# A change to a kernel

A Trainium2 kernel in raw Bass. Each change is traced through the code before it is run; then its result is given, and at the end why.

## The inputs

From the reference program:

~~~python
kernel_name = 'mk_conv_preact_d1_conv_nchw128_r2_94fca1'
~~~

The reference program's inputs, by name, type and shape:

~~~text
x: float32 [4, 64, 128, 128]
L0_conv_w_qkv: float32 [192, 64]
L0_conv_b_qkv: float32 [192]
L0_conv_w_dw: float32 [192, 1, 3, 3]
L0_conv_b_dw: float32 [192]
L0_conv_temperature: float32 [4, 1, 1]
L0_conv_w_mlp: float32 [64, 64]
L0_conv_b_mlp: float32 [64]
L0_conv_w_proj: float32 [64, 64]
L0_conv_b_proj: float32 [64]
~~~

## The kernel

This version passes the check below.

~~~python
from contextlib import ExitStack
import numpy as np
import concourse.bass as bass
from concourse import mybir
ALU = mybir.AluOpType
ACT = mybir.ActivationFunctionType
F32 = mybir.dt.float32
AX_X = mybir.AxisListType.X
B, C, H, W = 4, 64, 128, 128
HEADS, WS = 4, 8
HW = WS * WS
QKV = 3 * C
P = 2 * C
PAIRS = B // 2
TAPS = 9
EPS = 1e-5
BAND = 2 * WS
BANDS = H // BAND
CHUNKS = PAIRS * BANDS
COLS = W // WS
HALF = C // 2
NW = 4 * COLS
BATCH = 4
BATCHES = COLS // BATCH
STEPS = CHUNKS * BATCHES
PATCH = WS + 2
NPATCH = PATCH * PATCH
EDGES = 9
K = NPATCH + EDGES
FIXED = 3
WIDE = 2 * BATCH
STAT_ROWS = 512 // W
STATS = H // STAT_ROWS
SPLIT = 16
EDGE_CHUNKS = (1, BANDS - 1, BANDS, BANDS + 1, CHUNKS - 1)
NEG = -3.0e38
TAP_ROWS = 32
PX = 4
def units():
    order = [("build", n) for n in range(HW // PX)] + [("mean", 0), ("var", 0)]
    order += [("mix", 0, g) for g in range(COLS)] + [("dw", 0, v) for v in range(3 * HALF // SPLIT)]
    for i in range(STEPS):
        order += fillers(i)
    return {name: at for at, name in enumerate(order)}
def fillers(i):
    n, a = i // BATCHES + 1, i % BATCHES
    if n == CHUNKS:
        return []
    if a < 2:
        fill = [("mix", n, g) for g in range(8 * a, 8 * a + 8)]
    else:
        fill = [("dw", n, v) for v in range(3 * (a - 2), 3 * (a - 2) + 3)]
    if (n, a) == (BANDS - 1, 1):
        fill += [("mean", 1)]
    if (n, a) == (BANDS - 1, 2):
        fill += [("var", 1)]
    return fill
def build(nc, x, taps, hot, edges, weights, out):
    with ExitStack() as ctx:
        def sb(name, shape, dt=F32):
            return ctx.enter_context(nc.sbuf_tensor(name, shape, dt))
        def psum(name, shape):
            return ctx.enter_context(nc.psum_tensor(name, shape, F32))
        def sem(name):
            return ctx.enter_context(nc.semaphore(name))
        z = sb("z", [P, QKV, NW])
        dw = sb("dw", [P, QKV, HW])
        qkv = sb("qkv", [P, 2, 3, NW, HALF])
        staged = sb("staged", [P, 2, BAND, W])
        T = sb("T", [P, BAND + 2, W + 2])
        patches = sb("patches", [P, 2, COLS, NPATCH])
        seen = sb("seen", [P, 2, BAND // 2, W])
        scores = sb("scores", [P, WIDE, C])
        probs_t = sb("probs_t", [P, WIDE, C])
        v_t = sb("v_t", [P, BATCH * P])
        gate = sb("gate", [P, BATCH * P])
        mixed = sb("mixed", [P, 2, WS, BATCH * WS])
        neg_max = sb("neg_max", [P, WIDE])
        total = sb("total", [P, WIDE])
        inv_total = sb("inv_total", [P, WIDE])
        stats = sb("stats", [P, STATS, 6])
        mean_var = sb("mean_var", [P, 2])
        small = sb("small", [P, 8])
        zeros = sb("zeros", [P, 2 * (BAND + 2)])
        norm = sb("norm", [P, PAIRS, 2])
        sizes = (P, 2 * HW, 2 * P, QKV, C, HW, 1)
        consts = sb("consts", [P, sum(sizes)])
        at = [sum(sizes[:n]) for n in range(len(sizes) + 1)]
        group_mean, mlp_one, proj, w1, other_head, b_mlp, b_proj = (
            consts[:, at[n]:at[n + 1]] for n in range(len(sizes)))
        tap_w = sb("tap_w", [P, 3, QKV])
        hot_b = z[0:TAP_ROWS].rearrange("p c w -> p (c w)")[:, 0:HW * K].rearrange("p (x k) -> p x k", k=K)
        loaded = qkv[:].rearrange("p a k w c -> p (a k w c)").rearrange("p (r w) -> p r w", w=W)
        first = [loaded[:, n * BAND:(n + 1) * BAND] for n in range(6)] + [staged[:, n] for n in range(2)]
        work = [psum("work0", [P, 2, 512]), psum("work1", [P, 2, 512])]
        both_ps = psum("both_ps", [P, 2, 512])
        by_head = both_ps[:].rearrange("p h (g k) -> p h g k", g=BATCH)
        mix_ps = both_ps[:, 0]
        score_ps = psum("score_ps", [P, 2, 512])
        x_in = [sem(f"x_in{n}") for n in range(BANDS)]
        consts_in = sem("consts_in")
        taps_in = sem("taps_in")
        edges_in = sem("edges_in")
        t_in = sem("t_in")
        seen_in = [sem("seen_in0"), sem("seen_in1")]
        staged_in = [sem("staged_in0"), sem("staged_in1")]
        stored = [sem("stored0"), sem("stored1")]
        zeroed = sem("zeroed")
        taps_ready = sem("taps_ready")
        full = [sem("full0"), sem("full1")]
        free = [sem("free0"), sem("free1")]
        chain = sem("chain")
        first_copied = sem("first_copied")
        aggregated = sem("aggregated")
        centred = sem("centred")
        deviated = sem("deviated")
        seen_done = sem("seen_done")
        patches_ready = sem("patches_ready")
        scores_done = sem("scores_done")
        both_done = sem("both_done")
        mix_done = sem("mix_done")
        proj_done = sem("proj_done")
        masked = sem("masked")
        max_ready = sem("max_ready")
        shifted = sem("shifted")
        exp_ready = sem("exp_ready")
        total_ready = sem("total_ready")
        inv_ready = sem("inv_ready")
        probs_ready = sem("probs_ready")
        probs_t_ready = sem("probs_t_ready")
        v_t_ready = sem("v_t_ready")
        gate_biased = sem("gate_biased")
        gate_ready = sem("gate_ready")
        table_loaded = sem("table_loaded")
        mixed_ready = sem("mixed_ready")
        out_ready = sem("out_ready")
        number = units()
        halves = x.rearrange("(j b) c h w -> j (b c) h w", j=PAIRS)
        bands = out.rearrange("(j b) c h w -> j (b c) h w", j=PAIRS)
        def wait_full(engine, unit):
            engine.wait_ge(full[number[unit] % 2], number[unit] // 2 + 1)
        def wait_free(engine, unit):
            engine.wait_ge(free[number[unit] % 2], number[unit] // 2 + 1)
        def buffer(unit):
            return number[unit] % 2
        def band_rows(n):
            top = (n % BANDS) * BAND - 1
            return max(top, 0), min(top + BAND + 2, H), max(-top, 0)
        def evacuate_mix(engine, copy, n, g):
            unit = ("mix", n, g)
            wait_full(engine, unit)
            copy(z[0:NPATCH, :, 4 * g:4 * g + 4].rearrange("p c (b t) -> p c b t", t=2),
                 work[buffer(unit)][0:NPATCH, :, 0:2 * QKV].rearrange("p t (b c) -> p c b t", b=2)
                 ).then_inc(free[buffer(unit)], 1)
        def evacuate_dw(engine, copy, n, v):
            unit = ("dw", n, v)
            if n > 1:
                engine.wait_ge(both_done, (n - 1) * BATCHES)
            wait_full(engine, unit)
            kind, at = kind_of(v)
            copy(qkv[:, n % 2, kind, :, at:at + SPLIT],
                 work[buffer(unit)][:].rearrange("p a (c w) -> p w (a c)", w=NW)
                 ).then_inc(free[buffer(unit)], 1)
        def kind_of(v):
            return (2, 0, 1)[v // (HALF // SPLIT)], v % (HALF // SPLIT) * SPLIT
        block = ctx.enter_context(nc.Block())
        @block.sync
        def _(sp):
            def load_t(n):
                sp.wait_ge(patches_ready, n)
                lo, hi, to = band_rows(n)
                sp.dma_start(T[:, to:to + hi - lo, 1:1 + W], halves[n // BANDS, :, lo:hi, :]).then_inc(t_in, 16)
            def prefill(n):
                if n < 2:
                    sp.wait_ge(seen_done, 2 * BANDS)
                else:
                    sp.wait_ge(stored[n % 2], (n // 2) * 16)
                rows = slice((n % BANDS) * BAND, (n % BANDS + 1) * BAND)
                sp.dma_start(staged[:, n % 2], halves[n // BANDS, :, rows, :]).then_inc(staged_in[n % 2], 16)
            def load_seen(h):
                if h >= 2:
                    sp.wait_ge(seen_done, 2 * BANDS + h - 1)
                rows = slice(h * (BAND // 2), (h + 1) * (BAND // 2))
                sp.dma_start(seen[:, h % 2], halves[1, :, rows, :]).then_inc(seen_in[h % 2], 16)
            def mark_edges(n):
                wait_full(sp, ("dw", n - 1, 5))
                which = 0 if n % BANDS == 0 else 2 if n % BANDS == BANDS - 1 else 1
                sp.dma_start(z[NPATCH + FIXED:K].rearrange("p c w -> p (c w)"),
                             edges[which, FIXED:]).then_inc(edges_in, 16)
            def store(n):
                sp.wait_ge(out_ready, (n + 1) * BATCHES)
                rows = slice((n % BANDS) * BAND, (n % BANDS + 1) * BAND)
                sp.dma_start(bands[n // BANDS, :, rows, :], staged[:, n % 2]).then_inc(stored[n % 2], 16)
            for n in range(BANDS):
                sp.dma_start(first[n], halves[0, :, n * BAND:(n + 1) * BAND, :]).then_inc(x_in[n], 16)
            prefill(0)
            prefill(1)
            load_t(1)
            load_seen(0)
            load_seen(1)
            for n in range(CHUNKS):
                if n + 1 in EDGE_CHUNKS:
                    mark_edges(n + 1)
                if n < 4:
                    load_seen(4 * n + 2)
                if n:
                    store(n - 1)
                    if n + 1 < CHUNKS:
                        prefill(n + 1)
                if n < 4:
                    load_seen(4 * n + 3)
                if n + 2 < CHUNKS:
                    load_t(n + 2)
                if n < 3:
                    load_seen(4 * n + 4)
                    load_seen(4 * n + 5)
            last = CHUNKS - 1
            for a in range(BATCHES):
                sp.wait_ge(out_ready, last * BATCHES + a + 1)
                columns = slice(a * BATCH * WS, (a + 1) * BATCH * WS)
                sp.dma_start(bands[PAIRS - 1, :, H - BAND:H, columns],
                             staged[:, last % 2, :, columns]).then_inc(stored[last % 2], 16)
            sp.wait_ge(stored[0], 16 * (CHUNKS // 2))
            sp.wait_ge(stored[1], 16 * (CHUNKS // 2 - 1 + BATCHES))
        @block.gpsimd
        def _(pool):
            nc.gpsimd.memset(zeros[:], 0.0).then_inc(zeroed, 1)
        @block.scalar
        def _(act):
            act.dma_start(tap_w[0:TAP_ROWS], taps).then_inc(taps_in, 16)
            act.dma_start(hot_b, hot).then_inc(taps_in, 16)
            act.dma_start(consts[:], weights).then_inc(consts_in, 16)
            act.dma_start(z[NPATCH:K].rearrange("p c w -> p (c w)"), edges[0]).then_inc(edges_in, 16)
            def copy(to, of):
                return nc.scalar.activation(to, of, ACT.Copy)
            def evacuate_build(n):
                unit = ("build", n)
                wait_full(act, unit)
                copy(dw[0:K, :, n * PX:(n + 1) * PX].rearrange("p c (a x) -> p a x c", a=2),
                     work[buffer(unit)][0:K, :, 0:2 * QKV].rearrange("p a (x c) -> p a x c", x=2)
                     ).then_inc(free[buffer(unit)], 1)
            def deviation(pair):
                wait_free(act, ("var", pair))
                nc.scalar.activation(small[:, 3:4], small[:, 2:3], ACT.Sqrt).then_inc(deviated, 1)
            def exponent(i):
                act.wait_ge(shifted, i + 1)
                nc.scalar.activation(scores[:], scores[:], ACT.Exp).then_inc(exp_ready, 1)
            def v_up(i):
                act.wait_ge(gate_biased, i + 1)
                if i:
                    act.wait_ge(mix_done, i)
                nc.scalar.activation(v_t[:].rearrange("p (g h x) -> p h g x", g=BATCH, h=2), by_head[:, :, :, HW:],
                                     ACT.Copy).then_inc(v_t_ready, 1)
            def gelu(i):
                act.wait_ge(gate_biased, i + 1)
                nc.scalar.activation(gate[:], gate[:], ACT.Gelu).then_inc(gate_ready, 1)
                if i:
                    act.wait_ge(table_loaded, i)
                nc.scalar.activation(small[:, 7:8], zeros[:, 0:1], ACT.Exp).then_inc(table_loaded, 1)
            for n in range(HW // PX):
                evacuate_build(n)
            act.wait_ge(x_in[0], 16)
            act.wait_ge(x_in[1], 16)
            copy(T[:, 1:, 1:1 + W], loaded[:, 0:BAND + 1]).then_inc(first_copied, 1)
            deviation(0)
            act.wait_ge(zeroed, 1)
            for g in range(0, COLS, 2):
                evacuate_mix(act, copy, 0, g)
            for v in range(0, 6, 2):
                evacuate_dw(act, copy, 0, v)
            for i in range(STEPS):
                n, a = i // BATCHES + 1, i % BATCHES
                more = n < CHUNKS
                if more and a < 2:
                    evacuate_mix(act, copy, n, 8 * a)
                    evacuate_mix(act, copy, n, 8 * a + 1)
                if more and a >= 2:
                    evacuate_dw(act, copy, n, 3 * a - 6)
                exponent(i)
                v_up(i)
                if a >= 2:
                    gelu(i)
                if more and a < 2:
                    evacuate_mix(act, copy, n, 8 * a + 2)
                    evacuate_mix(act, copy, n, 8 * a + 3)
                if more and a >= 2:
                    evacuate_dw(act, copy, n, 3 * a - 5)
                if more and a < 2:
                    evacuate_mix(act, copy, n, 8 * a + 4)
                if (n, a) == (BANDS - 1, 3):
                    deviation(1)
                if a < 2:
                    gelu(i)
        @block.vector
        def _(dve):
            links = [0]
            def copy(to, of):
                return nc.vector.tensor_copy(to, of)
            def link(ins):
                links[0] += 1
                ins.then_inc(chain, 1)
                dve.wait_ge(chain, links[0])
            def aggregate(pair):
                dve.wait_ge(seen_done, 2 * BANDS * (pair + 1))
                nc.vector.bn_aggr(mean_var[:], stats[:].rearrange("p n k -> p (n k)")).then_inc(aggregated, 1)
            def centre(pair):
                unit = ("mean", pair)
                wait_full(dve, unit)
                mean = norm[:, pair, 0:1]
                nc.vector.tensor_copy(mean, work[buffer(unit)][:, 0, 0:1]).then_inc(free[buffer(unit)], 1)
                wait_free(dve, unit)
                link(nc.vector.tensor_tensor(small[:, 0:1], mean_var[:, 0:1], mean, ALU.subtract))
                nc.vector.scalar_tensor_tensor(small[:, 1:2], small[:, 0:1], small[:, 0:1], mean_var[:, 1:2],
                                               op0=ALU.mult, op1=ALU.add).then_inc(centred, 1)
            def variance(pair):
                unit = ("var", pair)
                wait_full(dve, unit)
                nc.vector.tensor_scalar(small[:, 2:3], work[buffer(unit)][:, 0, 0:1], EPS, None,
                                        ALU.add).then_inc(free[buffer(unit)], 1)
            def normaliser(pair):
                dve.wait_ge(deviated, pair + 1)
                link(nc.vector.reciprocal(small[:, 4:5], small[:, 3:4]))
                link(nc.vector.scalar_tensor_tensor(small[:, 5:6], small[:, 4:5], small[:, 4:5], small[:, 2:3],
                                                    op0=ALU.mult, op1=ALU.mult))
                link(nc.vector.tensor_scalar(small[:, 5:6], small[:, 5:6], -0.5, 1.5, ALU.mult, ALU.add))
                link(nc.vector.tensor_tensor(norm[:, pair, 1:2], small[:, 4:5], small[:, 5:6], ALU.mult))
            def pad(edge, pair):
                size = edge.shape[1] * edge.shape[2]
                over = zeros[:, 0:size] if size <= 2 * (BAND + 2) else zeros[:, 0:1].to_broadcast([P, size])
                over = over.rearrange("p (r c) -> p r c", r=edge.shape[1])
                link(nc.vector.tensor_scalar(edge, over, norm[:, pair, 0:1], None, ALU.add))
            def normalise(n):
                pair, band = n // BANDS, n % BANDS
                if n:
                    dve.wait_ge(t_in, n * 16)
                else:
                    dve.wait_ge(zeroed, 1)
                    dve.wait_ge(first_copied, 1)
                if band == 0:
                    pad(T[:, :, 0:W + 2:W + 1], pair)
                    pad(T[:, 0:1, :], pair)
                if band == BANDS - 1:
                    pad(T[:, BAND + 1:, :], pair)
                if n:
                    wait_full(dve, ("mix", n - 1, COLS - 1))
                for b in range(2):
                    rows = T[:, b * WS:b * WS + PATCH, :]
                    line = rows.ap[1][0]
                    windows = bass.AP(rows.tensor, rows.offset, [rows.ap[0], [WS, COLS], [line, PATCH], [1, PATCH]])
                    last = nc.vector.tensor_scalar(patches[:, b].rearrange("p w (r c) -> p w r c", r=PATCH), windows,
                                                   norm[:, pair, 0:1], norm[:, pair, 1:2], ALU.subtract, ALU.mult)
                last.then_inc(patches_ready, 1)
            def look(h):
                dve.wait_ge(seen_in[h % 2], (h // 2 + 1) * 16)
                for r in range(2):
                    last = nc.vector.bn_stats(stats[:, 2 * h + r], seen[:, h % 2, 4 * r:4 * r + 4])
                last.then_inc(seen_done, 1)
            def mix(i):
                dve.wait_ge(mix_done, i + 1)
                dve.wait_ge(gate_ready, i + 1)
                if i:
                    dve.wait_ge(proj_done, i)
                for h in range(2):
                    last = nc.vector.tensor_tensor(
                        mixed[:, h].rearrange("p r (g c) -> p g r c", g=BATCH),
                        mix_ps.rearrange("p (g h r c) -> p h g r c", g=BATCH, h=2, c=WS)[:, h],
                        gate[:].rearrange("p (g h r c) -> p h g r c", g=BATCH, h=2, c=WS)[:, h], ALU.mult)
                last.then_inc(mixed_ready, 1)
            def scores_up(i):
                dve.wait_ge(scores_done, i + 1)
                if i:
                    dve.wait_ge(probs_t_ready, i)
                over = [P, 2, BATCH, C]
                nc.vector.tensor_tensor(scores[:].rearrange("p (h g) d -> p h g d", h=2),
                                        score_ps[:, :, 0:BATCH * C].rearrange("p h (g d) -> p h g d", d=C),
                                        other_head.unsqueeze(1).unsqueeze(1).to_broadcast(over),
                                        ALU.add).then_inc(masked, 1)
                dve.wait_ge(masked, i + 1)
                nc.vector.tensor_reduce(neg_max[:], scores[:], AX_X, ALU.max, negate=True).then_inc(max_ready, 1)
                dve.wait_ge(max_ready, i + 1)
                nc.vector.tensor_tensor(scores[:], scores[:], neg_max[:].unsqueeze(2).to_broadcast([P, WIDE, C]),
                                        ALU.add).then_inc(shifted, 1)
            def gate_up(i):
                dve.wait_ge(both_done, i + 1)
                if i:
                    dve.wait_ge(mixed_ready, i)
                nc.vector.tensor_tensor(
                    gate[:].rearrange("p (g h y) -> p h g y", g=BATCH, h=2), by_head[:, :, :, 0:HW],
                    b_mlp.unsqueeze(1).unsqueeze(1).to_broadcast([P, 2, BATCH, HW]), ALU.add).then_inc(gate_biased, 1)
            def divide(i):
                dve.wait_ge(exp_ready, i + 1)
                nc.vector.tensor_reduce(total[:], scores[:], AX_X, ALU.add).then_inc(total_ready, 1)
                dve.wait_ge(total_ready, i + 1)
                nc.vector.reciprocal(inv_total[:], total[:]).then_inc(inv_ready, 1)
                dve.wait_ge(inv_ready, i + 1)
                nc.vector.tensor_tensor(scores[:], scores[:], inv_total[:].unsqueeze(2).to_broadcast([P, WIDE, C]),
                                        ALU.mult).then_inc(probs_ready, 1)
            def turn(i):
                dve.wait_ge(probs_ready, i + 1)
                if i:
                    dve.wait_ge(mix_done, i)
                nc.vector.transpose(probs_t[:].rearrange("p w d -> p (w d)"),
                                    scores[:].rearrange("p w d -> p (w d)")).then_inc(probs_t_ready, 1)
            def residual(i):
                n, a = i // BATCHES, i % BATCHES
                dve.wait_ge(proj_done, i + 1)
                dve.wait_ge(staged_in[n % 2], (n // 2 + 1) * 16)
                to = staged[:, n % 2, :, a * BATCH * WS:(a + 1) * BATCH * WS]
                for b in range(2):
                    half = to[:, b * WS:(b + 1) * WS]
                    last = nc.vector.scalar_tensor_tensor(
                        half, score_ps[:, b, BATCH * C:].rearrange("p (r c) -> p r c", r=WS),
                        b_proj, half, op0=ALU.add, op1=ALU.add)
                last.then_inc(out_ready, 1)
            dve.wait_ge(taps_in, 16 * 2)
            wide = tap_w[0:TAP_ROWS]
            nc.vector.tensor_tensor(wide[:, 0], wide[:, 0], wide[:, 1], ALU.mult).then_inc(taps_ready, 1)
            dve.wait_ge(taps_ready, 1)
            nc.vector.tensor_tensor(wide[:, 0], wide[:, 0], wide[:, 2], ALU.mult).then_inc(taps_ready, 1)
            for n in range(BANDS):
                dve.wait_ge(x_in[n], 16)
                for r in range(BAND // STAT_ROWS):
                    last = nc.vector.bn_stats(stats[:, n * (BAND // STAT_ROWS) + r],
                                              first[n][:, r * STAT_ROWS:(r + 1) * STAT_ROWS])
                last.then_inc(seen_done, 2)
            dve.wait_ge(consts_in, 16)
            aggregate(0)
            centre(0)
            variance(0)
            normaliser(0)
            normalise(0)
            for g in range(1, COLS, 2):
                evacuate_mix(dve, copy, 0, g)
            normalise(1)
            for v in range(1, 6, 2):
                evacuate_dw(dve, copy, 0, v)
            for i in range(STEPS):
                n, a = i // BATCHES + 1, i % BATCHES
                if i:
                    mix(i - 1)
                if (n, a) == (BANDS - 1, 2):
                    centre(1)
                if (n, a) == (BANDS - 1, 3):
                    variance(1)
                scores_up(i)
                gate_up(i)
                divide(i)
                turn(i)
                if n < CHUNKS and a >= 2:
                    evacuate_dw(dve, copy, n, 3 * a - 4)
                if i:
                    residual(i - 1)
                if i < 2 * BANDS:
                    look(i)
                if i == 2 * BANDS:
                    aggregate(1)
                if (n, a) == (BANDS - 1, 3):
                    normaliser(1)
                if a == 3 and n + 1 < CHUNKS:
                    normalise(n + 1)
                if n < CHUNKS and a < 2:
                    for g in range(8 * a + 5, 8 * a + 8):
                        evacuate_mix(dve, copy, n, g)
            mix(STEPS - 1)
            residual(STEPS - 1)
        @block.tensor
        def _(pe):
            def take(unit):
                if number[unit] > 1:
                    pe.wait_ge(free[buffer(unit)], number[unit] // 2)
                return work[buffer(unit)]
            def build_dw(n):
                unit = ("build", n)
                to = take(unit)
                for m in range(PX):
                    last = nc.tensor.matmul(to[0:K, m // 2, m % 2 * QKV:(m % 2 + 1) * QKV], hot_b[:, n * PX + m, :],
                                            tap_w[0:TAP_ROWS, 0], start=True, stop=True)
                last.then_inc(full[buffer(unit)], 1)
            def group_mean_of(pair):
                unit = ("mean", pair)
                to = take(unit)
                pe.wait_ge(aggregated, pair + 1)
                nc.tensor.matmul(to[:, 0, 0:1], group_mean, mean_var[:, 0:1], start=True,
                                 stop=True).then_inc(full[buffer(unit)], 1)
            def group_var_of(pair):
                unit = ("var", pair)
                to = take(unit)
                pe.wait_ge(centred, pair + 1)
                nc.tensor.matmul(to[:, 0, 0:1], group_mean, small[:, 1:2], start=True,
                                 stop=True).then_inc(full[buffer(unit)], 1)
            def mix_channels(n, g):
                unit = ("mix", n, g)
                to = take(unit)
                if g == 0:
                    pe.wait_ge(patches_ready, n + 1)
                for b in range(2):
                    for t in range(2):
                        image = slice(t * C, (t + 1) * C)
                        last = nc.tensor.matmul(
                            to[0:NPATCH, t, b * QKV:(b + 1) * QKV],
                            patches[image, b, g], w1[image],
                            start=True, stop=True)
                last.then_inc(full[buffer(unit)], 1)
            def depthwise(n, v):
                unit = ("dw", n, v)
                to = take(unit)
                if v == 0:
                    wait_free(pe, ("build", HW // PX - 2))
                    wait_free(pe, ("build", HW // PX - 1))
                    wait_free(pe, ("mix", n, COLS - 2))
                    wait_free(pe, ("mix", n, COLS - 1))
                    pe.wait_ge(edges_in, 16 * (1 + sum(n >= m for m in EDGE_CHUNKS)))
                kind, at = kind_of(v)
                for m in range(SPLIT):
                    for h in range(2):
                        c = kind * C + h * HALF + at + m
                        last = nc.tensor.matmul(to[h * HW:(h + 1) * HW, m // 8, m % 8 * NW:(m % 8 + 1) * NW],
                                                dw[0:K, c, :], z[0:K, c, :], start=True, stop=True)
                last.then_inc(full[buffer(unit)], 1)
            def fill(units):
                for unit in units:
                    if unit[0] == "mix":
                        mix_channels(*unit[1:])
                    elif unit[0] == "dw":
                        depthwise(*unit[1:])
                    elif unit[0] == "mean":
                        group_mean_of(unit[1])
                    else:
                        group_var_of(unit[1])
            def qkv_of(n):
                wait_free(pe, ("dw", n, 4))
                wait_free(pe, ("dw", n, 5))
            def windows(i, g):
                at = 4 * (i % BATCHES * BATCH + g)
                return qkv[:, i // BATCHES % 2, :, at:at + 4].rearrange("p k w c -> p k (w c)")
            def score(i):
                if i:
                    pe.wait_ge(masked, i)
                if i > 1:
                    pe.wait_ge(out_ready, i - 1)
                for g in range(BATCH):
                    q, k = windows(i, g)[:, 0], windows(i, g)[:, 1]
                    for b in range(2):
                        pair = slice(b * C, (b + 1) * C)
                        for h in range(2):
                            rows = slice(h * HW, (h + 1) * HW)
                            last = nc.tensor.matmul(score_ps[pair, h, g * C:(g + 1) * C], q[rows, pair], k[rows, pair],
                                                    start=True, stop=True)
                last.then_inc(scores_done, 1)
            def gates_and_turn(i):
                if i:
                    pe.wait_ge(mixed_ready, i)
                for g in range(BATCH):
                    for h in range(2):
                        rows = slice(h * HW, (h + 1) * HW)
                        last = nc.tensor.matmul(both_ps[:, h, g * 2 * HW:(g + 1) * 2 * HW], windows(i, g)[rows, 2],
                                                mlp_one[rows], start=True, stop=True)
                last.then_inc(both_done, 1)
            def apply_probs(i):
                pe.wait_ge(v_t_ready, i + 1)
                pe.wait_ge(gate_biased, i + 1)
                pe.wait_ge(probs_t_ready, i + 1)
                for g in range(BATCH):
                    for h in range(2):
                        at = slice((2 * g + h) * HW, (2 * g + h + 1) * HW)
                        for b in range(2):
                            rows = slice(b * C, (b + 1) * C)
                            last = nc.tensor.matmul(mix_ps[rows, at], probs_t[rows, h * BATCH + g, :], v_t[rows, at],
                                                    start=True, stop=True)
                last.then_inc(mix_done, 1)
            def project(i):
                pe.wait_ge(mixed_ready, i + 1)
                pe.wait_ge(masked, min(i + 2, STEPS))
                if i:
                    pe.wait_ge(out_ready, i)
                for h in range(2):
                    for b in range(2):
                        rows = slice(b * C, (b + 1) * C)
                        last = nc.tensor.matmul(score_ps[:, b, BATCH * C:], proj[rows, h * P:(h + 1) * P],
                                                mixed[rows, h].rearrange("p r c -> p (r c)"),
                                                start=(h == 0), stop=(h == 1))
                last.then_inc(proj_done, 1)
            pe.wait_ge(taps_in, 16 * 2)
            pe.wait_ge(taps_ready, 2)
            for n in range(HW // PX):
                build_dw(n)
            pe.wait_ge(consts_in, 16)
            group_mean_of(0)
            group_var_of(0)
            for g in range(COLS):
                mix_channels(0, g)
            for v in range(6):
                depthwise(0, v)
            for i in range(STEPS):
                units_now = fillers(i)
                cut = (2, 4, 6) if i % BATCHES < 2 else (1, 3, 3)
                if i % BATCHES == 0:
                    qkv_of(i // BATCHES)
                score(i)
                fill(units_now[:cut[0]])
                gates_and_turn(i)
                fill(units_now[cut[0]:cut[1]])
                if i:
                    project(i - 1)
                fill(units_now[cut[1]:cut[2]])
                apply_probs(i)
                fill(units_now[cut[2]:])
            project(STEPS - 1)
_ORDER = ("x", "taps", "hot", "edges", "weights")
def _hot():
    hot = np.zeros((TAP_ROWS, HW, K), np.float32)
    for y in range(WS):
        for x in range(WS):
            at = hot[:, y * WS + x]
            for tap in range(TAPS):
                dy, dx = divmod(tap, 3)
                at[tap, (y + dy) * PATCH + x + dx] = 1
                left, right = x == 0 and dx == 0, x == WS - 1 and dx == 2
                top, bottom = y == 0 and dy == 0, y == WS - 1 and dy == 2
                at[TAPS + tap, NPATCH:] = (1, -left, -right, -top, -bottom, top and left, top and right,
                                           bottom and left, bottom and right)
            at[2 * TAPS, NPATCH] = 1
    return hot.reshape(TAP_ROWS, HW * K)
def _edges():
    w = np.arange(NW)
    g, b = w // 4, w // 2 % 2
    rows = []
    for at in range(3):
        left, right = g == 0, g == COLS - 1
        top, bottom = (b == 0) & (at == 0), (b == 1) & (at == 2)
        rows.append(np.stack([w >= 0, left, right, top, bottom, top & left, top & right, bottom & left,
                              bottom & right]))
    return np.repeat(np.stack(rows)[:, :, None].astype(np.float32), QKV, 2).reshape(3, EDGES, QKV * NW)
def _other_head():
    head = np.arange(P) % C // (C // HEADS)
    return np.where(head[:, None] == head[None, :C], 0.0, NEG).astype(np.float32)
def kernel(x, L0_conv_w_qkv, L0_conv_b_qkv, L0_conv_w_dw, L0_conv_b_dw, L0_conv_temperature, L0_conv_w_mlp,
           L0_conv_b_mlp, L0_conv_w_proj, L0_conv_b_proj):
    import concourse.bacc as _bacc
    from concourse.bass_utils import run_bass_kernel_spmd as _run
    def two(a):
        z = np.zeros_like(a)
        return np.concatenate([np.concatenate([a, z], 1), np.concatenate([z, a], 1)], 0)
    def everywhere(row):
        return np.broadcast_to(row, (P, row.size))
    w_qkv, w_dw = np.asarray(L0_conv_w_qkv), np.asarray(L0_conv_w_dw).reshape(QKV, TAPS)
    b_qkv, b_dw = np.asarray(L0_conv_b_qkv), np.asarray(L0_conv_b_dw)
    f = w_qkv.dtype
    none = np.zeros((TAP_ROWS - 2 * TAPS - 1, QKV), f)
    ones = np.ones((TAPS, QKV), f)
    per_head = np.repeat(np.asarray(L0_conv_temperature).reshape(HEADS), C // HEADS)
    temper = np.concatenate([per_head, np.ones(2 * C, f)])
    chan = np.arange(P)
    group = (0.5 * (chan[:, None] // 2 == chan[None, :] // 2)).astype(f)
    w_proj = np.asarray(L0_conv_w_proj)
    halves = [two(w_proj[:, h * HALF:(h + 1) * HALF].T) for h in range(2)]
    arrays = {
        "x": np.asarray(x),
        "taps": np.concatenate([
            np.concatenate([w_dw.T, w_dw.T, b_dw[None], none]),
            np.concatenate([ones, np.broadcast_to(b_qkv, (TAPS, QKV)), ones[:1], none]),
            np.broadcast_to(temper, (TAP_ROWS, QKV))], 1),
        "hot": _hot(),
        "edges": _edges(),
        "weights": np.concatenate([
            group, np.concatenate([np.concatenate([np.asarray(L0_conv_w_mlp).T, np.eye(HW, dtype=f)], 1)] * 2),
            *(np.concatenate([h, h]) for h in halves), np.concatenate([w_qkv.T] * 2), _other_head(),
            everywhere(np.asarray(L0_conv_b_mlp)), np.concatenate([np.asarray(L0_conv_b_proj)] * 2).reshape(P, 1)], 1),
    }
    nc = _bacc.Bacc("TRN2", target_bir_lowering=False, num_devices=1)
    given, args = {}, []
    for name in _ORDER:
        a = np.ascontiguousarray(arrays[name])
        given[f"in_{name}"] = a
        args.append(nc.dram_tensor(f"in_{name}", a.shape, mybir.dt.from_np(a.dtype), kind="ExternalInput").ap())
    args.append(nc.dram_tensor("out_y", (B, C, H, W), F32, kind="ExternalOutput").ap())
    build(nc, *args)
    return _run(nc, [given], core_ids=[0]).results[0]["out_y"]
~~~

## The check

Each version is built for the chip and then run in the instruction-level simulator with its race detector on. The run must end, and the outputs must be finite and agree with the reference within bounds. A version can fail by a data race, a semaphore race, a deadlock, NaN or inf, wrong values, a read of memory that it has not written, or a refusal by the build. The simulator fills memory that was never written with NaN and refuses most reads of bytes that still belong to an earlier tile.

## Change 1, to the kernel above

~~~diff
--- before.py
+++ after.py
@@ -50,9 +50,9 @@
         fill = [("mix", n, g) for g in range(8 * a, 8 * a + 8)]
     else:
         fill = [("dw", n, v) for v in range(3 * (a - 2), 3 * (a - 2) + 3)]
+    if (n, a) == (BANDS - 1, 0):
+        fill += [("mean", 1)]
     if (n, a) == (BANDS - 1, 1):
-        fill += [("mean", 1)]
-    if (n, a) == (BANDS - 1, 2):
         fill += [("var", 1)]
     return fill
 def build(nc, x, taps, hot, edges, weights, out):
@@ -287,7 +287,7 @@
                     evacuate_dw(act, copy, n, 3 * a - 5)
                 if more and a < 2:
                     evacuate_mix(act, copy, n, 8 * a + 4)
-                if (n, a) == (BANDS - 1, 3):
+                if (n, a) == (BANDS - 1, 2):
                     deviation(1)
                 if a < 2:
                     gelu(i)
@@ -438,9 +438,9 @@
                 n, a = i // BATCHES + 1, i % BATCHES
                 if i:
                     mix(i - 1)
+                if (n, a) == (BANDS - 1, 1):
+                    centre(1)
                 if (n, a) == (BANDS - 1, 2):
-                    centre(1)
-                if (n, a) == (BANDS - 1, 3):
                     variance(1)
                 scores_up(i)
                 gate_up(i)
@@ -454,9 +454,9 @@
                     look(i)
                 if i == 2 * BANDS:
                     aggregate(1)
-                if (n, a) == (BANDS - 1, 3):
+                if (n, a) == (BANDS - 1, 2):
                     normaliser(1)
-                if a == 3 and n + 1 < CHUNKS:
+                if a == 2 and n + 1 < CHUNKS:
                     normalise(n + 1)
                 if n < CHUNKS and a < 2:
                     for g in range(8 * a + 5, 8 * a + 8):
~~~

### Trace

1. The diff, hunk by hunk.
- `fillers`: unit `("mean", 1)` moves from step (7,1) to (7,0), and `("var", 1)` from (7,2) to (7,1). Touches unit numbers, `work` parity, `full` and `free`.
- ACT: `deviation(1)` moves from a=3 to a=2 (`small[:, 3:4]`, `deviated`).
- DVE head: `centre(1)` moves to a=1 and `variance(1)` to a=2 (`norm`, `small`, `centred`, `free`).
- DVE tail: `normaliser(1)` moves to a=2, and `normalise(n + 1)` moves to a=2 for every chunk (`T`, `patches`, `t_in`, `patches_ready`).

2. Constants: BANDS 8, CHUNKS 16, BATCHES 4, STEPS 64. n=7 gives i=24..27. The new order is mix7.0..7, mean, mix7.8..15, var, dw7.0... `units()` is built from `fillers`, so numbers and parities follow on all engines.

3. Is the statistic ready for the earlier mean? `aggregate(1)` runs at i=16 and waits `seen_done` 32: 16 from the prologue plus 16 looks (i=0..15). PE waits `aggregated` 2 at i=24, eight steps later. Closed.

4. Does the mean close a cycle? At i=24 `units_now` has nine entries, and mix 6, mix 7 and mean follow `apply_probs(24)`. `take(mean)` needs mix7.6 freed, which DVE does at the end of step 24 (g=5,6,7). PE at i=25 issues `score(25)`, then mix7.8 (needs 7.7 freed) and mix7.9 (needs mean freed). DVE at i=25 runs `mix(24)`, needing `mix_done` 25 and `gate_ready` 25, both from step 24, then `centre(1)`, which waits only for the mean's full and frees it. Nothing there waits on mix7.9 or `scores_done` 26. ACT's mix7.9 evacuation waits on PE and holds nothing DVE needs before `centre(1)`. No cycle.

5. The var unit: PE issues it after `apply_probs(25)`. `take` needs mix7.14 freed (DVE, end of 25), and `centred` 2 came at the head of 25. At i=26 dw7.0 needs mix7.14 and mix7.15 freed, and dw7.1 needs var freed: `variance(1)` follows `mix(25)` at the head of DVE's step 26. ACT runs dw7.0, exponent, v_up, gelu, dw7.1, then `deviation(1)`. DVE evacuates dw7.2, does `residual(25)`, then `normaliser(1)` waits `deviated` 2. PE fills dw7.1 and dw7.2 before `project(25)`, whose waits are `mixed_ready` 26, `masked` 27 and `out_ready` 25; all are earlier on DVE. This chain ends.

6. Could another increment satisfy `wait_free(mean)`? The next unit on that buffer, mix7.9, is issued only after PE sees the mean's free, so each count has one source.

7. Scratch reuse: `small[:, 1:2]` was read by var 0, whose full DVE has awaited. `small[:, 2:3]` is rewritten after `deviated` 1. ACT's write to `small[:, 3:4]` follows var 1's free, itself after the linked `reciprocal` of pair 0. `norm` keeps a column pair per pair. Ordered.

8. Does `normalise` at a=2 overwrite `patches` while PE reads it? It does `wait_full(dve, ("mix", n - 1, COLS - 1))`. For the call normalise(2) at i=2 that is mix1.15, filled at i=1 and already evacuated by DVE. The Trainium skill's TensorE page says MATMULs complete in program order, so mix1.14 and all earlier reads are also over. The same holds at i=26 for mix7.15 and i=54 for mix14.15.

9. Can `t_in` arrive by a=2? SP iteration k issues `load_t(k + 2)` after `load_seen(4 * n + 3)`, which needs `seen_done` 16+4k+2, i.e. look(4k+1), at step 4k+1. At k=0: look(0), look(1), then T(2) is loaded, wanted at i=2 after look(2). The wait `patches_ready` 2 is from the prologue. `load_seen(4)` needs look(2), but stands after `load_t(2)`. At k=3: look(12), look(13), load_t(5), wanted at i=14. Fine.

10. Other SP waits: `store(k-1)` needs `out_ready` 4k, met by residual(4k-1) at step 4k. `prefill(k+1)` needs that store only. `mark_edges(k+1)` needs dw k.5, from step 4k-1. At k=6 all precede i=26; at k=13 load_t(15) precedes i=54. No wait reaches past step 4k+1.

11. `normalise(8)` uses pair 1: `norm[:, 1, 1:2]` is linked in `normaliser(1)` just before it, and the mean was awaited in `centre(1)`. `pad` writes T after `t_in` 128; the next load waits `patches_ready` 9. The last call, i=54, makes chunk 15; i=58 is excluded by `n + 1 < CHUNKS`.

12. Weighing: the riskiest new access is the `patches` and `T` rewrite one step earlier, closed by `wait_full` of mix n.15 and by `t_in`, whose SP prerequisites all lie at or before step 4k+1. No fault is found, so the forecast is a pass.

Verdict before the run: it passes the check (chance of passing: 93 in 100).

### Result

The version passed the check. It also gave the right result on a Trainium2 chip.

## Why change 1 passed

A near version read memory that it had not written, or went out of bounds:

~~~text
RuntimeError: Attempt to read data for sbuf tensor norm (id: 25) accessed memory that's uninitialized
~~~

From that version to this one:

~~~diff
--- before.py
+++ after.py
@@ -51,7 +51,7 @@
     else:
         fill = [("dw", n, v) for v in range(3 * (a - 2), 3 * (a - 2) + 3)]
+    if (n, a) == (BANDS - 1, 0):
+        fill += [("mean", 1)]
     if (n, a) == (BANDS - 1, 1):
-        fill += [("mean", 1)]
-    if (n, a) == (BANDS - 1, 2):
         fill += [("var", 1)]
     return fill
@@ -288,5 +288,5 @@
                 if more and a < 2:
                     evacuate_mix(act, copy, n, 8 * a + 4)
-                if (n, a) == (BANDS - 1, 3):
+                if (n, a) == (BANDS - 1, 2):
                     deviation(1)
                 if a < 2:
@@ -439,7 +439,7 @@
                 if i:
                     mix(i - 1)
+                if (n, a) == (BANDS - 1, 1):
+                    centre(1)
                 if (n, a) == (BANDS - 1, 2):
-                    centre(1)
-                if (n, a) == (BANDS - 1, 3):
                     variance(1)
                 scores_up(i)
@@ -455,5 +455,5 @@
                 if i == 2 * BANDS:
                     aggregate(1)
-                if (n, a) == (BANDS - 1, 3):
+                if (n, a) == (BANDS - 1, 2):
                     normaliser(1)
                 if a == 2 and n + 1 < CHUNKS:
~~~

The easiest place to break is `normalise(8)`, the first call with pair 1. It reads `norm[:, 1, 0:1]`, written in `centre(1)`, and `norm[:, 1, 1:2]`, written only by the last `link` of `normaliser(1)`. The change puts `normaliser(1)` at (7,2), directly before `normalise(n + 1)` on the same engine, and each `link` waits on `chain`.

The near version already had `if a == 2 and n + 1 < CHUNKS:` but kept `normaliser(1)` at (7,3). At i=26 it therefore called `normalise(8)` one step before the reciprocal deviation existed. The mean was present, since `centre(1)` ran at the head of that step. The unwritten bytes were `norm[:, 1, 1:2]`, and the message names `norm` as uninitialized.

Moving `normaliser(1)` alone would block (not run): it waits `deviated` 2, while `variance(1)` stood later on the same queue at (7,3). The change therefore moves the whole chain with it: mean, var, `deviation(1)`, `centre(1)` and `variance(1)` each go a step earlier. The inputs allow it: `aggregate(1)` runs at i=16.

The rewrite of `patches` is guarded by the wait on `("mix", n - 1, COLS - 1)`, and T by `t_in`. The deciding rule, write before first read, comes from the code and the message.

The trace in hindsight. The forecast was right. Step 11 decided it: `norm[:, 1, 1:2]` is linked just before `normalise(8)`, which is what the near version lacked. Steps 4 and 5 correctly show that the earlier mean and var units close no cycle.

One step is false. Step 10 says "No wait reaches past step 4k+1". `load_seen(4 * n + 4)` waits for look(4k+2) and `load_seen(4 * n + 5)` for look(4k+3), for k below 3. Both stand after `load_t(n + 2)` in the iteration, so the arrival of T is unaffected, as step 9 had noted for `load_seen(4)`.

The pass settles the doubt over a deadlock in the simulator. No step rested on left-out lines.

To carry over. When a consumer in a software pipeline moves a step earlier, find the iteration where it first uses a new table entry, and check that every producer of that entry, across all engines, has moved ahead of it too.
